# A change to a kernel

A Trainium2 kernel in raw Bass. Each change is traced through the code before it is run; then its result is given, and at the end why.

## The inputs

From the reference program:

~~~python
kernel_name = 'mk_conv_preact_d4_conv_nchw256_r4_dbd8c4'
~~~

The reference program's inputs, by name, type and shape:

~~~text
x: float32 [8, 64, 56, 56]
L0_conv_w1: float32 [12, 64]
L0_conv_b1: float32 [12]
L0_conv_w2: float32 [576, 12]
L0_conv_b2: float32 [576]
L0_conv_ws: float32 [9, 64]
L0_conv_bs: float32 [9]
L0_conv_fn_std: float32 [576]
L1_conv_Wq: float32 [8, 64]
L1_conv_bq: float32 [8]
L1_conv_Wk: float32 [8, 64]
L1_conv_bk: float32 [8]
L1_conv_Wv: float32 [64, 64]
L1_conv_bv: float32 [64]
L2_conv_weight: float32 [64, 64, 3, 3]
L2_conv_bias: float32 [64]
L3_conv_q_w: float32 [16, 64]
L3_conv_k_w: float32 [16, 64]
L3_conv_v_w: float32 [64, 64]
~~~

## The kernel

This version passes the check below. Parts that the changes do not touch are left out, as marked.

~~~python
from contextlib import ExitStack
import concourse.bass as bass
from concourse import mybir
F32 = mybir.dt.float32
F32R = mybir.dt.float32r
BF16 = mybir.dt.bfloat16
ALU = mybir.AluOpType
ACT = mybir.ActivationFunctionType
X = mybir.AxisListType.X
ds = bass.ds
B, C, H, W = 8, 64, 56, 56
P = 2 * C
GROUPS = B // 2
HW = H * W
ROWS = 8
CH = ROWS * W
NJ = HW // CH
PW = W + 2
PADDED = PW * (H + 2) + 4
TAPS = 9
MID = 12
CR = 8
DK = 16
GAIN_OVER_K = float(2.0 ** 0.5) / 3
THRESHOLD = 0.05
SP2 = 2 * PW
NSP = H // 2
PART = 2 * TAPS
PITCH = 32
QC = 128
NQ = -(-HW // QC)
KROWS = 6 * DK
QUART = CH // 4
BLK = 128
HWQ = -(-HW // BLK) * BLK
FINISH_STEP = 3
TILES = 2 * NJ
FIRST_TILES, PAIR_TILES = 4 * TILES, 7 * TILES
GROUP_TILES = FIRST_TILES + (NJ // 2) * PAIR_TILES
PSLOTS = 5
TAP_BANKS = 3
PE_TAPS = TAPS // 2 + 1
POOL_STEPS = 3
DVE_SUMS = (3, 7, 11, 15, 19, 23, 24)
TURN = 7
FRONT_XN = 7
FRONT_SF = 9
FRONT_ROOT = 18
TO_ACCP = 5
SPLIT_STEP = 19
ROWS_STEP = 21
FREE7 = range(8, SPLIT_STEP)
def plan_tiles():
    n, plan, held = SPLIT_STEP + 1, [], {4: 0, 5: 0, 7: 0}
    early, late = 3 * TILES, PAIR_TILES - 3 * TILES
    over = late - early
    steps = [i * n // early for i in range(early)]
# ... lines 58 to 61 left out
        bank = min(banks, key=lambda b: held[b])
# ... lines 63 to 65 left out
PLAN = plan_tiles()
COLS = {}
# ... lines 68 to 72 left out
WCOLS = _at
VEC = {"b2": (0, 9), "fn": (9, 18), "b1": (18, 19), "bk": (19, 20), "bq": (20, 21), "bv": (21, 22),
       "bc": (22, 23), "bs": (23, 32)}
VCOLS = 32
CST = {"ident": (0, P), "pair": (P, 2 * P), "half": (2 * P, 3 * P), "half8": (3 * P, 4 * P),
       "sel": (4 * P, (4 + TAPS) * P)}
CCOLS = (4 + TAPS) * P
def key_rows(j):
    return min(QC, HW - j * QC)
def pool_sums_upto(j):
    return sum(1 for i in range(max(j, 1) + 1) if i not in DVE_SUMS)
def dve_sums_upto(j):
    return sum(1 for i in range(j + 1) if i in DVE_SUMS)
POOL_SUMS = pool_sums_upto(NQ - 1)
NDVE = len(DVE_SUMS)
def tiles_at(step):
    return [i for i, (at, _, _) in enumerate(PLAN) if at == step]
def build(nc, x, w1t, b1, w2t, b2, wst, bs, fn, wq, bq, wkt, bk, wvt, bv, wc, bc, q3t, k3t, v3t, cst, out):
    with ExitStack() as ctx:
        def sb(name, shape, dt=F32):
            return ctx.enter_context(nc.sbuf_tensor(name, shape, dt))
        def sem(name):
            return ctx.enter_context(nc.semaphore(name))
        xin = sb("xin", [P, HW])
        xw = sb("xw", [P, HW])
        xnp = sb("xnp", [P, PADDED])
# ... lines 99 to 120 left out
        y1 = sb("y1", [2 * MID, 1])
        yf = sb("yf", [P, TAPS])
# ... lines 123 to 132 left out
        U = sb("U", [P, P])
# ... lines 134 to 136 left out
        VT = sb("VT", [QC, NQ, P])
# ... lines 138 to 144 left out
        SF = xnf[0:3 * PITCH, 0:HW // 2].bitcast(BF16)
# ... lines 146 to 155 left out
        PS = ctx.enter_context(nc.psum_tensor("PS", [P, 8, 512], F32))
        small = PS[:, 7, :]
        ACCB = 4
        OB = 6
        FB = 4
        SFB = 5
        front = PS[:, FB, :]
        sTb = PS[:, FB:SFB + 1, :].bitcast(BF16)
        rowb = PS[:, 7, :].bitcast(BF16)
        def pad_rows(t, r0, n, c0=0):
            return t[:, r0 * PW + c0:(r0 + n) * PW + c0].rearrange("p (r w) -> p r w", w=PW)[:, :, 0:W]
        def pad_rows_at(t, off, n):
            return t[:, ds(off, n * PW)].rearrange("p (r w) -> p r w", w=PW)[:, :, 0:W]
        def rows(ap):
            return ap.rearrange("p (r w) -> p r w", w=W)
        def wcol(name):
            return wz[:, COLS[name][0]:COLS[name][1]]
        def v(name, n=P):
            return vec[0:n, VEC[name][0]:VEC[name][1]]
# ... lines 175 to 183 left out
        dve_step = sem("dve_step")
# ... lines 185 to 192 left out
        xn_ready = [sem(f"xn_ready_{i}") for i in range(4)]
        mid_ready = sem("mid_ready")
        y1_ready = sem("y1_ready")
        y_ready = sem("y_ready")
# ... lines 197 to 201 left out
        sfp_ready = sem("sf_parts_ready")
# ... lines 203 to 209 left out
        l0_done = sem("l0_chunk_done")
# ... lines 211 to 243 left out
        recip = sem("reciprocals_ready")
# ... lines 245 to 250 left out
            def blk(name, a, n, p=cc):
                return wz[p, COLS[name][0] + a:COLS[name][0] + a + n]
# ... lines 253 to 265 left out
        LOADED = 16 * len(loads)
        FRONT_LINKS, LINKS = 23, 31
        block = ctx.enter_context(nc.Block())
        @block.sync
        def _(sp):
# ... lines 271 to 278 left out
            def spread(part):
                for h in range(2):
                    for dst, base, order in ((Qa, 2 * DK * h, (0, 0, 1, 0, 2, 1)),
                                             (Ka, 2 * DK * h + DK, (0, 1, 0, 2, 0, 1))):
                        for r in range(KROWS // DK):
                            if order[r] == part:
                                sp.dma_start(dst[DK * r:DK * r + DK, h, 0:HW],
                                             parts[base:base + DK, part, :]).then_inc(qk_loaded, 16)
            def store(g):
                with sp.Fori(0, NJ) as s:
                    sp.wait_ge(fin_done, NJ * g + s + 2)
                    sp.dma_start(out[g][:, ds(s * CH, CH)], xw[:, ds(s * CH, CH)]).then_inc(stored, 16)
            def group(g, last):
                for part, ready in enumerate((part_h, part_m, part_l)):
                    sp.wait_ge(ready, NJ * g + NJ)
                    spread(part)
                if not last:
                    sp.dma_start(xin[:, :], x[g + 1]).then_inc(x_loaded, 16)
                store(g)
# ... lines 298 to 301 left out
        def low_part(dve, g, j):
            c = slice(j * CH, (j + 1) * CH)
            dve.wait_ge(part_m, NJ * g + j + 1)
            nc.vector.tensor_tensor(parts[:, 2, c], rest[:, j, :], parts[:, 1, c],
                                    ALU.subtract).then_inc(part_l, 1)
        @block.vector
        def _(dve):
# ... lines 309 to 327 left out
            nc.vector.tensor_scalar(tneg, wcol("conv"), -THRESHOLD, None, ALU.is_lt)
            nc.vector.tensor_scalar(wcol("conv"), wcol("conv"), THRESHOLD, None, ALU.is_gt).then_inc(consts, 1)
            dve.wait_ge(consts, 1)
            nc.vector.tensor_tensor(wt[:, :], wcol("conv"), tneg, ALU.subtract).then_inc(consts, 1)
            wsv = wcol("ws").rearrange("p (h t) -> p h t", h=2)
            nc.vector.reduce_sum(wsm[:, 0:2], wsv, X)
# ... lines 334 to 337 left out
            nc.vector.scalar_tensor_tensor(out=v("bs"), in0=wsm[:, 2:3].to_broadcast([P, TAPS]),
                                           scalar=-1.0 / TAPS, in1=v("bs"), op0=ALU.mult,
                                           op1=ALU.add).then_inc(consts, 1)
            n = [0]
            def link(g, ins):
                n[0] += 1
                ins.then_inc(dve_step, 1)
                dve.wait_ge(dve_step, LINKS * g + n[0])
            def chunk_stats(src, j):
                return nc.vector.bn_stats(st6[:, j, :], src[:, j * CH:(j + 1) * CH])
            def mean_var(g, layer, last):
                link(g, last)
                nc.vector.memset(idle[:, :], 0.0)
                nc.vector.bn_aggr(mv[:, :], st6[:, :, :].rearrange("p a b -> p (a b)")).then_inc(gn_mean[layer], 1)
            def squares(g, layer, bank):
                dve.wait_ge(gn_pm[layer], g + 1)
                link(g, nc.vector.tensor_tensor(dm[:, :], mv[:, 0:1], bank[:, 0:1], ALU.subtract))
                nc.vector.scalar_tensor_tensor(out=sq[:, :], in0=dm[:, :], scalar=dm[:, :], in1=mv[:, 1:2],
                                               op0=ALU.mult, op1=ALU.add).then_inc(gn_sq[layer], 1)
            def var_eps(g, layer, bank):
                dve.wait_ge(gn_pv[layer], g + 1)
                nc.vector.tensor_scalar(ve[:, :], bank[:, 1:2], 1e-5, None, ALU.add).then_inc(gn_ve[layer], 1)
            def bias(g, layer, bank):
                dve.wait_ge(gn_rstd[layer], g + 1)
                nc.vector.scalar_tensor_tensor(out=nb[:, :], in0=bank[:, 0:1], scalar=-1.0, in1=rstd[:, :],
                                               op0=ALU.mult, op1=ALU.mult).then_inc(gn_nb[layer], 1)
            def stats(g, layer, last):
                mean_var(g, layer, last)
                squares(g, layer, small)
                var_eps(g, layer, small)
                bias(g, layer, small)
            def front_stats(g):
                n[0] = 0
                dve.wait_ge(x_loaded, 16 * g + 16)
                for i in range(NJ - 1):
                    chunk_stats(xin, i)
                mean_var(g, 0, chunk_stats(xin, NJ - 1))
            def front_bias(g):
                bias(g, 0, front)
                nc.vector.tensor_tensor(pooled[:, 0:1], dm[:, :], rstd[:, :], ALU.mult).then_inc(pooled_ready, 1)
            def front_mid(g):
                dve.wait_ge(mid_ready, g + 1)
                nc.vector.tensor_scalar(y1[:, :], front[0:2 * MID, 2:3], v("b1", 2 * MID), 0.0,
                                        ALU.add, ALU.max).then_inc(y1_ready, 1)
            def front_centre(g):
                dve.wait_ge(y_ready, g + 1)
                link(g, nc.vector.tensor_tensor(yf[:, :], front[:, 8:8 + TAPS], v("b2"), ALU.add))
                link(g, nc.vector.reduce_sum(ys[:, 0:1], yf[:, :], X))
                link(g, nc.vector.tensor_scalar(ys[:, 1:2], ys[:, 0:1], 1.0 / TAPS, None, ALU.mult))
                link(g, nc.vector.tensor_scalar(yf[:, :], yf[:, :], ys[:, 1:2], None, ALU.subtract))
                link(g, nc.vector.tensor_tensor(ysq[:, :], yf[:, :], yf[:, :], ALU.mult))
                link(g, nc.vector.reduce_sum(ys[:, 2:3], ysq[:, :], X))
                nc.vector.tensor_scalar(ys[:, 3:4], ys[:, 2:3], 1.0 / (TAPS - 1), None,
                                        ALU.mult).then_inc(yvar_ready, 1)
            def front_channel_filter(g):
                dve.wait_ge(ysd_ready, g + 1)
                link(g, nc.vector.tensor_scalar(ys[:, 5:6], ys[:, 4:5], 1e-10, None, ALU.add))
                link(g, nc.vector.reciprocal(ys[:, 0:1], ys[:, 5:6]))
                link(g, nc.vector.scalar_tensor_tensor(out=cf[:, :], in0=yf[:, :], scalar=ys[:, 0:1], in1=v("fn"),
                                                       op0=ALU.mult, op1=ALU.mult))
            def per_pixel(i):
                return sfs[:, i, :].unsqueeze(2).to_broadcast([SP2, 2 * NSP, TAPS])
            def front_sum_squares(g):
                dve.wait_ge(sfT_ready, g + 1)
                link(g, nc.vector.tensor_tensor(
                    sf[:, :, :], PS[0:SP2, SFB, 0:2 * NSP * TAPS].rearrange("p (n t) -> p n t", t=TAPS),
                    v("bs", SP2).unsqueeze(1).to_broadcast([SP2, 2 * NSP, TAPS]), ALU.add))
                link(g, nc.vector.tensor_tensor(sf2[:, :, :], sf[:, :, :], sf[:, :, :], ALU.mult))
                nc.vector.reduce_sum(sfs[:, 2, :], sf2[:, :, :], X).then_inc(sfvar_ready, 1)
            def front_parts(g):
                dve.wait_ge(sfsd_ready, g + 1)
                link(g, nc.vector.tensor_scalar(sfs[:, 0, :], sfs[:, 4, :], 1e-30, None, ALU.add))
                link(g, nc.vector.reciprocal(sfs[:, 1, :], sfs[:, 0, :]))
                link(g, nc.vector.scalar_tensor_tensor(out=sfs[:, 3, :], in0=sfs[:, 2, :], scalar=0.5 / (TAPS - 1),
                                                       in1=sfs[:, 1, :], op0=ALU.mult, op1=ALU.mult))
                link(g, nc.vector.scalar_tensor_tensor(out=sfs[:, 5, :], in0=sfs[:, 4, :], scalar=0.5,
                                                       in1=sfs[:, 3, :], op0=ALU.mult, op1=ALU.add))
                link(g, nc.vector.tensor_scalar(sfs[:, 0, :], sfs[:, 5, :], 1e-10, None, ALU.add))
                link(g, nc.vector.reciprocal(sfs[:, 3, :], sfs[:, 0, :]))
                link(g, nc.vector.scalar_tensor_tensor(out=sf[:, :, :], in0=sf[:, :, :], scalar=GAIN_OVER_K,
                                                       in1=per_pixel(3), op0=ALU.mult, op1=ALU.mult))
                sfv = sf[:, :, :].rearrange("p (n b) t -> p n (b t)", b=2)
                sf2v = sf2[:, :, :].rearrange("p (n b) t -> p n (b t)", b=2)
                link(g, nc.vector.tensor_copy(sfp[:, :, 0, 0:PART], sfv))
                link(g, nc.vector.tensor_tensor(sf2v, sfv, sfp[:, :, 0, 0:PART], ALU.subtract))
                link(g, nc.vector.tensor_copy(sfp[:, :, 1, 0:PART], sf2v))
                nc.vector.tensor_tensor(sfp[:, :, 2, 0:PART], sf2v, sfp[:, :, 1, 0:PART],
                                        ALU.subtract).then_inc(sfp_ready, 1)
                assert n[0] == FRONT_LINKS, n[0]
            def group(g, more):
                n[0] = FRONT_LINKS
                def tap(j, t):
                    k = NJ * g + j
                    dve.wait_ge(tap_ready, TAPS * k + t + 1)
                    if t % 2 == 0:
                        dve.wait_ge(tap_added, PE_TAPS * k + t // 2 + 1)
                    elif t < 7:
                        dve.wait_ge(pool_step, POOL_STEPS * k + (1 if t < 5 else 3))
                    else:
                        dve.wait_ge(pooltaps, k + 1)
                    nc.vector.scalar_tensor_tensor(
                        out=rows(prod[:, t, :]), in0=rows(PS[:, t % TAP_BANKS, 0:CH]), scalar=cf[:, t:t + 1],
                        in1=pad_rows_at(xnp, j * (ROWS * PW) + (t // 3) * PW + t % 3, ROWS),
                        op0=ALU.mult, op1=ALU.mult).then_inc(prod_ready, 1)
                def l0_sum(j):
                    dve.wait_ge(tap_added, PE_TAPS * (NJ * g + j + 2))
                    dve.wait_ge(pooltaps, NJ * g + j + 2)
                    dve.wait_ge(stored, 16 * (NJ * g + 1))
                    nc.vector.tensor_tensor(xw[:, ds(j * CH, CH)], PS[:, ACCB, 0:CH], pu[:, 2, :],
                                            ALU.add).then_inc(l0_done, 1)
                for t in range(TAPS):
                    tap(0, t)
                with dve.Fori(1, NJ) as j:
                    for t in range(TAPS):
                        if t == 3:
                            l0_sum(j - 1)
                        tap(j, t)
                l0_sum(NJ - 1)
                dve.wait_ge(l0_done, NJ * g + NJ + 1)
                for i in range(NJ - 1):
                    chunk_stats(xw, i)
                stats(g, 1, chunk_stats(xw, NJ - 1))
                nc.vector.tensor_tensor(pooled[:, 1:2], dm[:, :], rstd[:, :], ALU.mult).then_inc(pooled_ready, 1)
                dve.wait_ge(km_ps, g + 1)
                link(g, nc.vector.tensor_tensor(km[:, 0:1], small[0:2 * CR, 20:21], v("bk", 2 * CR), ALU.add))
                nc.vector.tensor_tensor(km[:, 1:2], km[:, 0:1], v("bq", 2 * CR), ALU.mult).then_inc(km_ready, 1)
                dve.wait_ge(u_ps, g + 1)
                link(g, nc.vector.tensor_copy(uc[:, :], small[:, 21:23]))
                nc.vector.tensor_scalar(U[:, :], halfm, uc[:, 0:1], None, ALU.mult).then_inc(U_ready, 1)
                def l1_add(j):
                    dve.wait_ge(gated_ready, NJ * g + j + 1)
                    nc.vector.tensor_tensor(xw[:, j * CH:(j + 1) * CH], xw[:, j * CH:(j + 1) * CH],
                                            gated[:, j % 2, :], ALU.add).then_inc(l1_done, 1)
                for j in range(NJ):
                    dve.wait_ge(att_ready, NJ * g + j + 1)
                    if j >= 2:
                        dve.wait_ge(l1_done, NJ * g + j - 1)
                    nc.vector.scalar_tensor_tensor(out=gated[:, j % 2, :], in0=PS[:, j % 3, 0:CH], scalar=v("bv"),
                                                   in1=att[:, j % 2, :], op0=ALU.add,
                                                   op1=ALU.mult).then_inc(gated_ready, 1)
                    if j >= 2:
# ... lines 479 to 487 left out
                for j in range(NJ):
                    dve.wait_ge(xn_ready[2], NJ * g + j + 1)
                    nc.vector.tensor_tensor(pad_rows(xl, ROWS * j + 1, ROWS, 1), pad_rows(xnp, ROWS * j + 1, ROWS, 1),
                                            pad_rows(xh, ROWS * j + 1, ROWS, 1).bitcast(F32),
                                            ALU.subtract).then_inc(xl_ready, 1)
                for j in range(NJ):
                    c = slice(j * CH, (j + 1) * CH)
                    dve.wait_ge(conv_ready, NJ * g + j + 1)
                    nc.vector.scalar_tensor_tensor(out=xw[:, c], in0=PS[:, j, 0:CH], scalar=v("bc"), in1=xw[:, c],
                                                   op0=ALU.add, op1=ALU.add).then_inc(l2_done, 1)
                    if j:
                        dve.wait_ge(l2_done, NJ * g + j)
# ... lines 500 to 511 left out
                def max_tile(i, base, bank):
                    dve.wait_ge(mx_ready, base + i + 1)
                    nc.vector.reduce_max(nmt[:, i // NJ, i % NJ:i % NJ + 1], PS[0:BLK, bank, 0:CH], X,
                                         negate=True).then_inc(mx_free, 1)
                def split_max(sidx, tiles, a, n):
                    def step(ins, k):
                        ins.then_inc(mxstep, 1)
                        dve.wait_ge(mxstep, 4 * sidx + k)
                    dve.wait_ge(mx_free, tiles + 1)
                    m, rest_ = nm[:, 0, 0:n], nm[:, 1, 0:n]
                    step(nc.vector.tensor_reduce(m, nmt[:, a:a + n, :], X, ALU.min), 1)
                    step(nc.vector.tensor_copy(mp[:, 0:n, 0], m), 2)
                    step(nc.vector.tensor_tensor(rest_, m, mp[:, 0:n, 0], ALU.subtract), 3)
                    step(nc.vector.tensor_copy(mp[:, 0:n, 1], rest_), 4)
                    nc.vector.tensor_tensor(mp[:, 0:n, 2], rest_, mp[:, 0:n, 1], ALU.subtract).then_inc(negm, 1)
                def reciprocals(sidx, i):
                    if i == 0:
                        dve.wait_ge(d_ready, sidx + 2)
                        dve.wait_ge(fin_done, sidx + 1)
                    ins = nc.vector.reciprocal(Rr[:, i * QUART:(i + 1) * QUART], PS[:, 7, i * QUART:(i + 1) * QUART])
                    if i == 3:
                        ins.then_inc(recip, 1)
                def front_at(j):
                    if j == 0:
                        front_stats(g + 1)
                    elif j == 3:
                        squares(g + 1, 0, front)
                    elif j == 4:
                        var_eps(g + 1, 0, front)
                    elif j == 6:
                        front_bias(g + 1)
                    elif j == 8:
                        front_mid(g + 1)
                    elif j == 10:
                        front_centre(g + 1)
                    elif j == 12:
                        front_channel_filter(g + 1)
                    elif j == 16:
                        front_sum_squares(g + 1)
                    elif j == 20:
                        front_parts(g + 1)
                def superblock(sidx, half, base, first):
                    if half == 2:
                        assert n[0] == LINKS, n[0]
                    for j in range(NQ):
                        if half == 2 and more:
                            front_at(j)
                        if half < 2:
                            for i in tiles_at(NQ * half + j):
                                max_tile(i, base, PLAN[i][1])
                            if j == SPLIT_STEP:
                                if half == 0:
                                    split_max(sidx + 1, base + 3 * TILES, 0, 6)
                                else:
                                    split_max(sidx + 1, base + PAIR_TILES, 6, 8)
                        if FINISH_STEP <= j < FINISH_STEP + 4 and not first:
                            reciprocals(sidx - 1, j - FINISH_STEP)
                        if j in DVE_SUMS:
                            r = key_rows(j)
                            dve.wait_ge(exp_done, NQ * sidx + j + 1)
                            e = Pb[0:r, j % PSLOTS, :, :]
                            if j == DVE_SUMS[0]:
                                dve.wait_ge(d_ready, sidx + 1)
                                nc.vector.tensor_copy(accD[0:r, :, :], e).then_inc(psum_dve, 1)
                            else:
                                dve.wait_ge(psum_dve, NDVE * (sidx + 1) + dve_sums_upto(j) - 1)
                                nc.vector.tensor_tensor(accD[0:r, :, :], accD[0:r, :, :], e,
                                                        ALU.add).then_inc(psum_dve, 1)
                for i in range(FIRST_TILES):
                    max_tile(i, GROUP_TILES * g, 4 + i % 4)
                split_max(NJ * g, GROUP_TILES * g + FIRST_TILES, 0, 8)
                def pair_of(t, first):
                    base = GROUP_TILES * g + FIRST_TILES + PAIR_TILES * t
                    superblock(NJ * g + 2 * t, 0, base, first)
                    superblock(NJ * g + 2 * t + 1, 1, base, False)
                pair_of(0, True)
                with dve.Fori(1, NJ // 2) as t:
                    pair_of(t, False)
                superblock(NJ * g + NJ - 1, 2, 0, False)
                for i in range(4):
                    reciprocals(NJ * g + NJ - 1, i)
            front_stats(0)
            squares(0, 0, front)
            var_eps(0, 0, front)
            front_bias(0)
            front_mid(0)
            front_centre(0)
            front_channel_filter(0)
            front_sum_squares(0)
            front_parts(0)
            with dve.Fori(0, GROUPS - 1) as g:
                group(g, True)
            group(GROUPS - 1, False)
        @block.scalar
        def _(act):
            act.sem_inc(pv_done, PSLOTS)
            act.wait_ge(borders, 1)
            def normalise_chunk(dst, src, j, done):
                nc.scalar.activation(dst, rows(src[:, j * CH:(j + 1) * CH]), ACT.Identity,
                                     bias=nb[:, :], scale=rstd[:, :]).then_inc(done, 1)
            def padded(t, j):
                return pad_rows(t, ROWS * j + 1, ROWS, 1)
            def load_table(func):
                nc.scalar.activation(junk[:, 0:1], ones[:, 0:1], func)
            def front_normalise(g, j):
                if j == 0:
                    act.wait_ge(gn_nb[0], g + 1)
                normalise_chunk(padded(xnp, j), xin, j, xn_ready[0])
            def front_root(g):
                act.wait_ge(sfvar_ready, g + 1)
                nc.scalar.activation(sfs[:, 4, :], sfs[:, 2, :], ACT.Sqrt, scale=1.0 / (TAPS - 1)).then_inc(sfsd_ready, 1)
            def front_spatial_filter(g, j):
                act.wait_ge(sft_ready, NJ * g + j + 1)
                nc.scalar.activation(rows(SF[:, j * CH:(j + 1) * CH]), pad_rows(sTb[0:3 * PITCH, j % 2, :], 0, ROWS),
                                     ACT.Copy).then_inc(SF_ready, 1)
            def group(g, more):
                act.wait_ge(gn_nb[1], g + 1)
                for j in range(NJ):
                    normalise_chunk(padded(xnp, j), xw, j, xn_ready[1])
                act.wait_ge(U_ready, g + 1)
                for j in range(NJ):
                    act.wait_ge(l1_ps, NJ * g + j + 1)
                    if j >= 2:
                        act.wait_ge(gated_ready, NJ * g + j - 1)
                    nc.scalar.activation(att[:, j % 2, :], PS[:, 3 + j % 3, 0:CH], ACT.Sigmoid,
                                         bias=uc[:, 1:2]).then_inc(att_ready, 1)
                act.wait_ge(gn_nb[2], g + 1)
                for j in range(NJ):
                    src = rows(xw[:, j * CH:(j + 1) * CH])
                    nc.scalar.activation(pad_rows(xh, ROWS * j + 1, ROWS, 1), src, ACT.Identity,
                                         bias=nb[:, :], scale=rstd[:, :])
                    nc.scalar.activation(pad_rows(xnp, ROWS * j + 1, ROWS, 1), src, ACT.Identity,
                                         bias=nb[:, :], scale=rstd[:, :]).then_inc(xn_ready[2], 1)
                act.wait_ge(gn_nb[3], g + 1)
                for j in range(NJ):
                    normalise_chunk(rows(xnf[:, j * CH:(j + 1) * CH]), xw, j, xn_ready[3])
                def middle_part(j):
                    act.wait_ge(rest_h, NJ * g + j + 1)
                    nc.scalar.activation(parts[:, 1, j * CH:(j + 1) * CH], rest[:, j, :],
                                         ACT.Copy).then_inc(part_m, 1)
# ... lines 652 to 668 left out
                def max_rows(sidx, col, n):
                    act.wait_ge(mrow_ps, sidx + 1)
                    nc.scalar.activation(Qa[KROWS:KROWS + 3, :, ds(col, n * BLK)],
                                         rowb[KROWS:KROWS + 3, :].rearrange("p (h n) -> p h n", h=2)[:, :, 0:n * BLK],
                                         ACT.Copy).then_inc(mrow, 1)
                def exps(sidx, steps, odd, rows_of=None, front_of=None):
                    for j in steps:
                        r = key_rows(j)
                        act.wait_ge(st_ready, NQ * sidx + j + 1)
                        act.wait_ge(pv_done, NQ * sidx + j + 1)
                        i = (j - PSLOTS) % NQ
                        if i in DVE_SUMS:
                            act.wait_ge(psum_dve, NDVE * (sidx + (j >= PSLOTS)) + dve_sums_upto(i))
                        else:
                            act.wait_ge(psum_pool, POOL_SUMS * (sidx + (j >= PSLOTS)) + pool_sums_upto(i))
                        b = 2 * ((j + odd) % 2)
                        nc.scalar.activation(Pb[0:r, j % PSLOTS, :, :], PS[0:r, b:b + 2, 0:CH],
                                             ACT.Exp).then_inc(exp_done, 1)
                        if j == ROWS_STEP + 2 and rows_of:
                            max_rows(sidx + 1, *rows_of)
                        if front_of is not None:
                            if FRONT_XN <= j < FRONT_XN + NJ:
                                front_normalise(front_of, j - FRONT_XN)
                            if j == FRONT_ROOT:
                                front_root(front_of)
                def copy_output(sidx):
                    act.wait_ge(pv_done, NQ * (sidx + 1) + PSLOTS)
                    act.wait_ge(fin_done, sidx + 1)
                    nc.scalar.activation(Osb[:, :], PS[:, OB, 0:CH], ACT.Copy).then_inc(ocopy, 1)
                max_rows(NJ * g, 0, 4)
                exps(NJ * g, range(0, TURN), 0)
                with act.Fori(0, NJ // 2) as t:
                    n = NJ * g + 2 * t
                    exps(n, range(TURN, NQ), 0, (2 * CH * t + 4 * BLK, 3))
                    exps(n + 1, range(0, 1), 1)
                    copy_output(n)
                    exps(n + 1, range(1, NQ), 1, (2 * CH * t + 2 * CH, 4))
                    exps(n + 2, range(0, 1), 0)
                    copy_output(n + 1)
                    exps(n + 2, range(1, TURN), 0)
                exps(NJ * g + NJ - 1, range(TURN, NQ), 0, None, g + 1 if more else None)
                if more:
                    for j in range(NJ):
                        front_spatial_filter(g + 1, j)
                copy_output(NJ * g + NJ - 1)
            for j in range(NJ):
                front_normalise(0, j)
            front_root(0)
            for j in range(NJ):
                front_spatial_filter(0, j)
            with act.Fori(0, GROUPS - 1) as g:
                group(g, True)
            group(GROUPS - 1, False)
        @block.gpsimd
        def _(pool):
# ... lines 724 to 728 left out
            STEPS = 2 * NJ
            def power(g, layer):
                pool.wait_ge(gn_ve[layer], g + 1)
                nc.gpsimd.tensor_tensor(rstd[:, :], ve[:, :], mhalf[:, :], ALU.pow).then_inc(gn_rstd[layer], 1)
            def channel_root(g):
                pool.wait_ge(yvar_ready, g + 1)
                nc.gpsimd.tensor_tensor(ys[:, 4:5], ys[:, 3:4], phalf[:, :], ALU.pow).then_inc(ysd_ready, 1)
            def group(g, more):
                with pool.Fori(0, NJ) as j:
                    k = NJ * g + j
                    pool.wait_ge(pooltaps, k + 1)
                    pool.wait_ge(prod_ready, TAPS * k + 4 + TAP_BANKS)
                    nc.gpsimd.tensor_tensor(pu[:, 0, :], prod[:, 1, :], prod[:, 3, :], ALU.add).then_inc(pool_step, 1)
                    pool.wait_ge(pool_step, POOL_STEPS * (k + 1) + 1)
                    nc.gpsimd.tensor_tensor(pu[:, 1, :], pu[:, 0, :], xin[:, ds(j * CH, CH)], ALU.add).then_inc(pool_step, 1)
                    pool.wait_ge(pool_step, POOL_STEPS * (k + 1) + 2)
                    pool.wait_ge(prod_ready, TAPS * k + 6 + TAP_BANKS)
                    nc.gpsimd.tensor_tensor(pu[:, 0, :], pu[:, 1, :], prod[:, 5, :], ALU.add).then_inc(pool_step, 1)
                    pool.wait_ge(pool_step, POOL_STEPS * (k + 1) + 3)
                    pool.wait_ge(prod_ready, TAPS * k + 8 + TAP_BANKS)
                    pool.wait_ge(l0_done, k + 1)
                    nc.gpsimd.tensor_tensor(pu[:, 2, :], pu[:, 0, :], prod[:, 7, :], ALU.add).then_inc(pooltaps, 1)
                power(g, 1)
                power(g, 2)
                power(g, 3)
                def finish(sidx, s):
                    pool.wait_ge(ocopy, sidx + 2)
                    pool.wait_ge(recip, sidx + 2)
                    nc.gpsimd.tensor_tensor(fin[:, :], Osb[:, :], Rr[:, :], ALU.mult).then_inc(fin_step, 1)
                    pool.wait_ge(fin_step, sidx + 1)
                    nc.gpsimd.tensor_tensor(xw[:, ds(s * CH, CH)], xw[:, ds(s * CH, CH)], fin[:, :],
                                            ALU.add).then_inc(fin_done, 1)
                def superblock(sidx, s, first, front=False):
                    for j in range(1, NQ):
                        if front and j == 5:
                            power(g + 1, 0)
                        if front and j == 12:
                            channel_root(g + 1)
                        if j not in DVE_SUMS:
                            pool.wait_ge(exp_done, NQ * sidx + j + 1)
                            if j == 1:
                                nc.gpsimd.tensor_tensor(accQ[:, :, :], Pb[:, 0, :, :], Pb[:, 1, :, :],
                                                        ALU.add).then_inc(psum_pool, 2)
                                continue
                            if j == TO_ACCP:
                                pool.wait_ge(d_ready, sidx + 1)
                            pool.wait_ge(psum_pool, POOL_SUMS * (sidx + 1) + pool_sums_upto(j) - 1)
                            nc.gpsimd.tensor_tensor((accQ if j < TO_ACCP else accP)[:, :, :],
                                                    (accQ if j <= TO_ACCP else accP)[:, :, :],
                                                    Pb[:, j % PSLOTS, :, :], ALU.add).then_inc(psum_pool, 1)
                        if j == FINISH_STEP + 5 and not first:
                            finish(sidx - 1, s - 1)
                superblock(NJ * g, 0, True)
                with pool.Fori(1, NJ - 1) as s:
                    superblock(NJ * g + s, s, False)
                superblock(NJ * g + NJ - 1, NJ - 1, False, more)
                finish(NJ * g + NJ - 1, NJ - 1)
# ... lines 786 to 791 left out
        def _(pe):
            mm = nc.tensor.matmul
            pe.sem_inc(tap_added, PE_TAPS)
            pe.sem_inc(l0_done, 1)
            pe.wait_ge(consts, 4)
            pe.wait_ge(w_loaded, LOADED)
            def pair_mean(g, layer, bank):
                pe.wait_ge(gn_mean[layer], g + 1)
                mm(bank[:, 0:1], pair, mv[:, 0:1], start=True, stop=True).then_inc(gn_pm[layer], 1)
            def pair_var(g, layer, bank):
                pe.wait_ge(gn_sq[layer], g + 1)
                mm(bank[:, 1:2], pair, sq[:, :], start=True, stop=True).then_inc(gn_pv[layer], 1)
            def front_mid(g):
                pe.wait_ge(pooled_ready, 2 * g + 1)
                mm(front[0:2 * MID, 2:3], wcol("w1"), pooled[:, 0:1], start=True, stop=True).then_inc(mid_ready, 1)
            def front_channel_filter(g):
                pe.wait_ge(y1_ready, g + 1)
                for t in range(TAPS):
                    last = mm(front[:, 8 + t:9 + t], wcol("w2")[0:2 * MID, t * P:(t + 1) * P], y1[:, :],
                              start=True, stop=True)
                last.then_inc(y_ready, 1)
            def front_spatial_filter(g, j):
                pe.wait_ge(xn_ready[0], NJ * g + j + 1)
                for i in range(4 * j, 4 * j + 4):
                    last = mm(PS[0:SP2, SFB, i * PART:(i + 1) * PART], xnp[:, (2 * i + 1) * PW + 1:(2 * i + 3) * PW + 1],
                              wcol("ws"), start=True, stop=True)
                if j == NJ - 1:
                    last.then_inc(sfT_ready, 1)
            def front_transpose(g, j):
                if j == 0:
                    pe.wait_ge(sfp_ready, g + 1)
                if j >= 2:
                    pe.wait_ge(SF_ready, NJ * g + j - 1)
                for i in range(4):
                    last = nc.tensor.transpose(sTb[0:3 * PITCH, j % 2, i * SP2:(i + 1) * SP2],
                                               sfp[:, 4 * j + i, :, :].rearrange("p a b -> p (a b)"),
                                               identb[0:SP2, 0:SP2])
                last.then_inc(sft_ready, 1)
            def group(g, more):
                def pair_stats(layer):
                    pair_mean(g, layer, small)
                    pair_var(g, layer, small)
                def spread_tap(j, t):
                    k = NJ * g + j
                    pe.wait_ge(prod_ready, TAPS * k + t + 1)
                    mm(PS[:, t % TAP_BANKS, 0:CH], selb[:, t, :], SF[:, ds(j * CH, CH)],
                       start=True, stop=True).then_inc(tap_ready, 1)
                def add_tap(j, t):
                    k = NJ * g + j
                    pe.wait_ge(prod_ready, TAPS * k + t + 1 + TAP_BANKS)
                    if t == 0:
                        pe.wait_ge(l0_done, k + 1)
                    mm(PS[:, ACCB, 0:CH], identf, prod[:, t, :], start=(t == 0),
                       stop=(t == TAPS - 1)).then_inc(tap_added, 1)
                def taps(j, first):
                    for t in range(TAPS):
                        spread_tap(j, t)
                        if t in (1, 2) and not first:
                            add_tap(j - 1, 4 + 2 * t)
                        if t in (4, 6, 8):
                            add_tap(j, t - 4)
                pe.wait_ge(SF_ready, NJ * (g + 1))
                taps(0, True)
                with pe.Fori(1, NJ) as j:
                    taps(j, False)
                add_tap(NJ - 1, TAPS - 3)
                add_tap(NJ - 1, TAPS - 1)
                pair_stats(1)
                pe.wait_ge(pooled_ready, 2 * g + 2)
                mm(small[0:2 * CR, 20:21], wcol("wk"), pooled[:, 1:2], start=True, stop=True).then_inc(km_ps, 1)
                pe.wait_ge(km_ready, g + 1)
                mm(small[:, 21:22], wcol("wq")[0:2 * CR], km[:, 0:1], start=True, stop=True)
                mm(small[:, 22:23], half8[0:2 * CR], km[:, 1:2], start=True, stop=True).then_inc(u_ps, 1)
                for j in range(NJ):
                    pe.wait_ge(xn_ready[1], NJ * g + j + 1)
                    if j == 0:
                        pe.wait_ge(U_ready, g + 1)
# ... lines 869 to 871 left out
                    mm(PS[:, j % 3, 0:CH], wcol("wv"), xnj, start=True, stop=True)
                    mm(PS[:, 3 + j % 3, 0:CH], U[:, :], xnj, start=True, stop=True).then_inc(l1_ps, 1)
                pair_stats(2)
                def convolve(j, need):
                    pe.wait_ge(xl_ready, NJ * g + need)
                    for src in (xh, xl):
                        for t in range(TAPS):
                            last = mm(PS[:, j, 0:CH], wt[:, t * P:(t + 1) * P],
                                      pad_rows_at(src, j * (ROWS * PW) + (t // 3) * PW + t % 3, ROWS),
                                      start=(src is xh and t == 0), stop=(src is xl and t == TAPS - 1))
                    last.then_inc(conv_ready, 1)
                with pe.Fori(0, NJ - 1) as j:
                    convolve(j, j + 2)
                convolve(NJ - 1, NJ)
                pair_stats(3)
                for j in range(NJ):
                    pe.wait_ge(xn_ready[3], NJ * g + j + 1)
                    mm(PS[0:4 * DK, j, 0:CH], wcol("qk3"), xnf[:, j * CH:(j + 1) * CH],
                       start=True, stop=True).then_inc(qk_ps, 1)
                for j in range(NQ):
# ... lines 892 to 896 left out
                    if j % 4 == 3 or j == NQ - 1:
                        last.then_inc(v_ps, 1)
                def max_tile(i, base, bank, left, col):
                    blk, h, t = i // TILES, i // NJ % 2, i % NJ
                    pe.wait_ge(mx_free, base + left + 1)
                    mm(PS[0:BLK, bank, 0:CH], Qa[0:KROWS, h, ds(col + blk * BLK, BLK)],
                       Ka[0:KROWS, h, t * CH:(t + 1) * CH], start=True, stop=True).then_inc(mx_ready, 1)
                def max_rows(sidx, n):
                    pe.wait_ge(negm, sidx + 1)
                    for i in range(2 * n):
                        at = (i % 2) * 4 * BLK + (i // 2) * BLK
                        last = nc.tensor.transpose(rowb[KROWS:KROWS + 3, at:at + BLK], mp[:, i, :], identb[:, :])
                    last.then_inc(mrow_ps, 1)
                def scores(k, s, h):
                    j = k % NQ
                    r = key_rows(j)
                    ins = mm(PS[0:r, 2 * (k % 2) + h, 0:CH], Ka[0:KROWS + 3, h, j * QC:j * QC + r],
                             Qa[0:KROWS + 3, h, ds(s * CH, CH)], start=True, stop=True)
                    if h == 1:
                        ins.then_inc(st_ready, 1)
                def denominators(sidx):
                    pe.wait_ge(psum_pool, POOL_SUMS * (sidx + 2))
                    pe.wait_ge(psum_dve, NDVE * (sidx + 2))
                    for h in range(2):
                        mm(PS[C * h:C * h + C, 7, 0:CH], ones[:, :], accP[:, h, :], start=True, stop=False)
                        last = mm(PS[C * h:C * h + C, 7, 0:CH], ones[:, :], accD[:, h, :], start=False, stop=True)
                    last.then_inc(d_ready, 1)
                def front_at(j):
                    if j == 2:
                        pair_mean(g + 1, 0, front)
                    elif j == 3:
                        pair_var(g + 1, 0, front)
                    elif j == 7:
                        front_mid(g + 1)
                    if j == 9:
                        front_channel_filter(g + 1)
                    if FRONT_SF <= j < FRONT_SF + NJ:
                        front_spatial_filter(g + 1, j - FRONT_SF)
                def superblock(s, half, base, col, first):
                    sidx = NJ * g + s
                    seen7 = False
                    for j in range(NQ):
                        k = NQ * (half % 2) + j
                        tiles = [] if half == 2 else tiles_at(k)
                        def next_tile(seen7):
                            if tiles:
                                i = tiles.pop(0)
                                if PLAN[i][1] == 7 and not seen7:
                                    pe.wait_ge(recip, sidx + 1)
                                    seen7 = True
                                max_tile(i, base, PLAN[i][1], PLAN[i][2], col)
                            return seen7
                        pe.wait_ge(exp_done, NQ * sidx + j + 1)
                        if j == 0:
                            pe.wait_ge(ocopy, sidx + 1)
                        for h in range(2):
                            last = mm(PS[C * h:C * h + C, OB, 0:CH], VT[:, j, C * h:C * h + C],
                                      Pb[:, j % PSLOTS, h, :], start=(j == 0), stop=(j == NQ - 1))
                        last.then_inc(pv_done, 1)
                        for h in range(2):
                            if j < NQ - 2 or half < 2:
                                if j == NQ - 2 and h == 0:
                                    pe.wait_ge(mrow, sidx + 2)
                                scores(k + 2, s + (j >= NQ - 2), h)
                            seen7 = next_tile(seen7)
                        while tiles:
                            seen7 = next_tile(seen7)
                        if j == FINISH_STEP - 1 and not first:
                            denominators(sidx - 1)
                        if half == 2 and more:
                            front_at(j)
                        if j == ROWS_STEP and half < 2:
                            max_rows(sidx + 1, 3 + half)
                def pair_of(t, first):
                    base = GROUP_TILES * g + FIRST_TILES + PAIR_TILES * t
                    col = 2 * CH * t + 4 * BLK
                    superblock(2 * t, 0, base, col, first)
                    superblock(2 * t + 1, 1, base, col, False)
# ... lines 975 to 979 left out
                pe.wait_ge(mrow, NJ * g + 1)
                for j in range(2):
                    for h in range(2):
                        scores(j, 0, h)
                pair_of(0, True)
                with pe.Fori(1, NJ // 2) as t:
                    pair_of(t, False)
                superblock(NJ - 1, 2, 0, 0, False)
                denominators(NJ * g + NJ - 1)
                if more:
                    for j in range(NJ):
                        front_transpose(g + 1, j)
            pair_mean(0, 0, front)
            pair_var(0, 0, front)
            front_mid(0)
            for j in range(NJ):
                front_spatial_filter(0, j)
            front_channel_filter(0)
            for j in range(NJ):
                front_transpose(0, j)
            with pe.Fori(0, GROUPS - 1) as g:
                group(g, True)
# ... lines 1002 to 1015 left out
def kernel(**inputs):
# ... lines 1017 to 1036 left out
    args = [nc.dram_tensor(k, w.shape, mybir.dt.from_np(w.dtype), kind="ExternalInput").ap()
            for k, w in arrays.items()]
    out = nc.dram_tensor("out", (GROUPS, P, HW), F32, kind="ExternalOutput").ap()
# ... lines 1040 to 1043 left out
~~~

## The check

Each version is built for the chip and then run in the instruction-level simulator with its race detector on. The run must end, and the outputs must be finite and agree with the reference within bounds. A version can fail by a data race, a semaphore race, a deadlock, NaN or inf, wrong values, a read of memory that it has not written, or a refusal by the build. The simulator fills memory that was never written with NaN and refuses most reads of bytes that still belong to an earlier tile.

## Change 1, to the kernel above

~~~diff
--- before.py
+++ after.py
@@ -44,8 +44,9 @@
 DVE_SUMS = (3, 7, 11, 15, 19, 23, 24)
 TURN = 7
 FRONT_XN = 7
-FRONT_SF = 9
-FRONT_ROOT = 18
+FRONT_SF = 8
+FRONT_TR = (20, 20, 21, 22, 23, 24, 24)
+FRONT_ROOT = 16
 TO_ACCP = 5
 SPLIT_STEP = 19
 ROWS_STEP = 21
@@ -381,7 +382,7 @@
                                         ALU.add, ALU.max).then_inc(y1_ready, 1)
             def front_centre(g):
                 dve.wait_ge(y_ready, g + 1)
-                link(g, nc.vector.tensor_tensor(yf[:, :], front[:, 8:8 + TAPS], v("b2"), ALU.add))
+                link(g, nc.vector.tensor_tensor(yf[:, :], small[:, 8:8 + TAPS], v("b2"), ALU.add))
                 link(g, nc.vector.reduce_sum(ys[:, 0:1], yf[:, :], X))
                 link(g, nc.vector.tensor_scalar(ys[:, 1:2], ys[:, 0:1], 1.0 / TAPS, None, ALU.mult))
                 link(g, nc.vector.tensor_scalar(yf[:, :], yf[:, :], ys[:, 1:2], None, ALU.subtract))
@@ -395,6 +396,7 @@
                 link(g, nc.vector.reciprocal(ys[:, 0:1], ys[:, 5:6]))
                 link(g, nc.vector.scalar_tensor_tensor(out=cf[:, :], in0=yf[:, :], scalar=ys[:, 0:1], in1=v("fn"),
                                                        op0=ALU.mult, op1=ALU.mult))
+                assert n[0] == FRONT_LINKS, n[0]
             def per_pixel(i):
                 return sfs[:, i, :].unsqueeze(2).to_broadcast([SP2, 2 * NSP, TAPS])
             def front_sum_squares(g):
@@ -423,7 +425,6 @@
                 link(g, nc.vector.tensor_copy(sfp[:, :, 1, 0:PART], sf2v))
                 nc.vector.tensor_tensor(sfp[:, :, 2, 0:PART], sf2v, sfp[:, :, 1, 0:PART],
                                         ALU.subtract).then_inc(sfp_ready, 1)
-                assert n[0] == FRONT_LINKS, n[0]
             def group(g, more):
                 n[0] = FRONT_LINKS
                 def tap(j, t):
@@ -449,13 +450,15 @@
                     tap(0, t)
                 with dve.Fori(1, NJ) as j:
                     for t in range(TAPS):
-                        if t == 3:
+                        if t == 4:
                             l0_sum(j - 1)
                         tap(j, t)
+                dve.wait_ge(l0_done, NJ * (g + 1))
+                for i in range(NJ - 2):
+                    chunk_stats(xw, i)
                 l0_sum(NJ - 1)
+                chunk_stats(xw, NJ - 2)
                 dve.wait_ge(l0_done, NJ * g + NJ + 1)
-                for i in range(NJ - 1):
-                    chunk_stats(xw, i)
                 stats(g, 1, chunk_stats(xw, NJ - 1))
                 nc.vector.tensor_tensor(pooled[:, 1:2], dm[:, :], rstd[:, :], ALU.mult).then_inc(pooled_ready, 1)
                 dve.wait_ge(km_ps, g + 1)
@@ -542,14 +545,14 @@
                         front_bias(g + 1)
                     elif j == 8:
                         front_mid(g + 1)
-                    elif j == 10:
+                    elif j == 15:
+                        front_sum_squares(g + 1)
+                    elif j == 18:
+                        front_parts(g + 1)
+                    elif j == 19:
                         front_centre(g + 1)
-                    elif j == 12:
+                    elif j == 22:
                         front_channel_filter(g + 1)
-                    elif j == 16:
-                        front_sum_squares(g + 1)
-                    elif j == 20:
-                        front_parts(g + 1)
                 def superblock(sidx, half, base, first):
                     if half == 2:
                         assert n[0] == LINKS, n[0]
@@ -595,10 +598,10 @@
             var_eps(0, 0, front)
             front_bias(0)
             front_mid(0)
+            front_sum_squares(0)
+            front_parts(0)
             front_centre(0)
             front_channel_filter(0)
-            front_sum_squares(0)
-            front_parts(0)
             with dve.Fori(0, GROUPS - 1) as g:
                 group(g, True)
             group(GROUPS - 1, False)
@@ -625,11 +628,14 @@
                 nc.scalar.activation(rows(SF[:, j * CH:(j + 1) * CH]), pad_rows(sTb[0:3 * PITCH, j % 2, :], 0, ROWS),
                                      ACT.Copy).then_inc(SF_ready, 1)
             def group(g, more):
+                load_table(ACT.Sigmoid)
                 act.wait_ge(gn_nb[1], g + 1)
-                for j in range(NJ):
+                for j in range(4):
                     normalise_chunk(padded(xnp, j), xw, j, xn_ready[1])
                 act.wait_ge(U_ready, g + 1)
                 for j in range(NJ):
+                    if j + 3 < NJ and j:
+                        normalise_chunk(padded(xnp, j + 3), xw, j + 3, xn_ready[1])
                     act.wait_ge(l1_ps, NJ * g + j + 1)
                     if j >= 2:
                         act.wait_ge(gated_ready, NJ * g + j - 1)
@@ -689,6 +695,9 @@
                         if front_of is not None:
                             if FRONT_XN <= j < FRONT_XN + NJ:
                                 front_normalise(front_of, j - FRONT_XN)
+                            for i in range(NJ):
+                                if FRONT_TR[i] == j - 1:
+                                    front_spatial_filter(front_of, i)
                             if j == FRONT_ROOT:
                                 front_root(front_of)
                 def copy_output(sidx):
@@ -709,7 +718,8 @@
                 exps(NJ * g + NJ - 1, range(TURN, NQ), 0, None, g + 1 if more else None)
                 if more:
                     for j in range(NJ):
-                        front_spatial_filter(g + 1, j)
+                        if FRONT_TR[j] == NQ - 1:
+                            front_spatial_filter(g + 1, j)
                 copy_output(NJ * g + NJ - 1)
             for j in range(NJ):
                 front_normalise(0, j)
@@ -762,7 +772,7 @@
                     for j in range(1, NQ):
                         if front and j == 5:
                             power(g + 1, 0)
-                        if front and j == 12:
+                        if front and j == 21:
                             channel_root(g + 1)
                         if j not in DVE_SUMS:
                             pool.wait_ge(exp_done, NQ * sidx + j + 1)
@@ -807,7 +817,7 @@
             def front_channel_filter(g):
                 pe.wait_ge(y1_ready, g + 1)
                 for t in range(TAPS):
-                    last = mm(front[:, 8 + t:9 + t], wcol("w2")[0:2 * MID, t * P:(t + 1) * P], y1[:, :],
+                    last = mm(small[:, 8 + t:9 + t], wcol("w2")[0:2 * MID, t * P:(t + 1) * P], y1[:, :],
                               start=True, stop=True)
                 last.then_inc(y_ready, 1)
             def front_spatial_filter(g, j):
@@ -848,8 +858,8 @@
                         spread_tap(j, t)
                         if t in (1, 2) and not first:
                             add_tap(j - 1, 4 + 2 * t)
-                        if t in (4, 6, 8):
-                            add_tap(j, t - 4)
+                        if t in (5, 7, 8):
+                            add_tap(j, {5: 0, 7: 2, 8: 4}[t])
                 pe.wait_ge(SF_ready, NJ * (g + 1))
                 taps(0, True)
                 with pe.Fori(1, NJ) as j:
@@ -928,10 +938,14 @@
                         pair_var(g + 1, 0, front)
                     elif j == 7:
                         front_mid(g + 1)
-                    if j == 9:
+                    elif j == 17:
+                        pe.wait_ge(recip, NJ * g + NJ)
                         front_channel_filter(g + 1)
                     if FRONT_SF <= j < FRONT_SF + NJ:
                         front_spatial_filter(g + 1, j - FRONT_SF)
+                    for i in range(NJ):
+                        if FRONT_TR[i] == j:
+                            front_transpose(g + 1, i)
                 def superblock(s, half, base, col, first):
                     sidx = NJ * g + s
                     seen7 = False
@@ -986,9 +1000,6 @@
                     pair_of(t, False)
                 superblock(NJ - 1, 2, 0, 0, False)
                 denominators(NJ * g + NJ - 1)
-                if more:
-                    for j in range(NJ):
-                        front_transpose(g + 1, j)
             pair_mean(0, 0, front)
             pair_var(0, 0, front)
             front_mid(0)
~~~

### Trace

1. Hunks, in order.
 - Constants: FRONT_SF 9 to 8, FRONT_ROOT 18 to 16, new FRONT_TR (20,20,21,22,23,24,24).
 - `front_centre` reads `small[:, 8:17]` (bank 7) instead of `front` (bank 4); the link assert moves.
 - DVE taps: `l0_sum(j - 1)` at t==4; layer 1 chunk statistics split around `l0_sum(NJ - 1)`.
 - DVE front steps: sum_squares 15, parts 18, centre 19, channel_filter 22; prologue reordered alike.
 - ACT: Sigmoid table load, layer 1 normalise split 4+3, SF copies inside `exps`.
 - Pool: `channel_root` at step 21.
 - PE: w2 products to bank 7 at step 17 behind a `recip` wait; adds 0, 2, 4 after spreads 5, 7, 8; transposes at FRONT_TR steps, tail loop removed.

2. Is the link count still right? Front stats 1, squares 1, sum_squares 2, parts 10, centre 6, channel filter 3: 23 = FRONT_LINKS. Channel filter is now last in both orders, so the moved assert holds. `dve_step` values follow trace order, which is issue order.

3. Bank 7 at step 17, g=0: `denominators(5)` writes it at PE step 2, and DVE reciprocals(5) read it at steps 3 to 6. `finish(sidx)` waits `recip >= sidx + 2`, so reciprocals(5) brings recip to 7. The new wait is `NJ * g + NJ` = 7. The read is finished before the write. The earlier row transposes in bank 7 were read by ACT before `mrow`, which PE waited on before the scores of this superblock.

4. Can `denominators(6)` overwrite columns 8:17 before DVE reads them? It waits `psum_dve >= NDVE * (sidx + 2)`, which needs the sum of step 24. DVE reads the columns at step 19 under a link. Closed. Bank 7 also has no max tile in half 2 (`tiles = [] if half == 2`). In the prologue the next bank 7 writer is `pair_mean(g, 1, small)`, behind a DVE semaphore.

5. Banks 4 and 5. PE steps 8..14 write bank 5; DVE step 8 reads bank 4 column 2, so the banks differ. DVE reads bank 5 in sum_squares, before `sfp_ready`. The transposes start behind `pe.wait_ge(sfp_ready, g + 1)`. By then no DVE read of bank 4 or 5 remains, because centre reads bank 7 now. Transpose 2 reuses bank 4 after SF_ready reaches 7(g+1)+1, meaning copy 0 is done; the others follow the same rule.

6. Does the front form a cycle?
 - PE step 8 spatial filter 0 needs the normalise of ACT step 7. Spatial filter 6 at PE step 14 needs ACT step 13.
 - DVE 15 needs `sfT_ready` of PE 14, which needs exp 14. ACT's root after exp 16 needs DVE 15; scores for 16 were issued in PE 14 ahead of `front_at`.
 - DVE 18 needs ACT 16. DVE 19 needs PE 17, which needs exp 17, y1_ready (DVE 8) and recip (DVE 6). Exp 17 needs the Pool sum 12, now free of the root.
 - Pool 21 needs yvar from DVE 19; it comes after sum 20, hence exp 20, which needs DVE sum 15. DVE 22 needs Pool 21. Exps 22 and 23 need Pool sums 17 and 18, and exp 24 needs DVE sum 19; none needs DVE 22.
 No cycle.

7. SF copies: `FRONT_TR[i] == j - 1` gives copies 0,1 at ACT 21, 2 at 22, 3 at 23, 4 at 24; copies 5,6 run after the loop (NQ-1 = 24). PE 21 transposes 2 and needs copy 0; PE 22 needs copy 1; PE 23 needs copy 2; PE 24 needs copies 3 and 4. Copy 4 needs transpose 4 of PE 23. Each copy runs once, the sum is 7, and `taps` waits `SF_ready >= NJ * (g + 1)`. No cycle here either.

8. SF is a view of `xnf` and is now written while the last superblock runs. Who else uses those bytes then? Printed superblock code reads Ka, Qa, VT, Pb, accQ, accP, accD, not xnf. The declaration of xnf is left out, so an alias cannot be judged.

9. Taps on PE: spreads 0,1, add(j-1,6), 2, add(j-1,8), 3,4,5, add 0, 6,7, add 2, 8, add 4. Five adds per chunk, order 0,2,4,6,8 kept, so `tap_added` thresholds name the same adds. add 0 waits `l0_done >= k + 1`: l0_sum(k-1), which DVE now runs after tap(j,3). Tap 3 needs spread 3, which is before add 0. l0_sum(j-1) needs add(j-1,8), which follows spread 2. Spread 5 needs product 2. Middle trip j=3 runs; for j=0 the initial l0_done of 1 serves.

10. Pool beside it: chunk k-1's last step waits `l0_done >= k`, i.e. l0_sum(k-2). l0_sum(k-1) waits pooltaps k+1. Tap 3 needs only Pool's first step of k-1. `pu[:, 2, :]` is rewritten only after l0_done k+1. Closed. For the last trip, adds 6 and 8 of chunk 6 come after the loop and satisfy l0_sum(6).

11. Statistics: after the loop l0_done is 1+7g+6 = 7(g+1), exactly the new wait, covering xw chunks 0..5. Chunks 0..4, then 5, read written data; chunk 6 reads after 7g+8. `st6` has its other six slots before the linked last one.

12. ACT layer 1: chunks 0..3, then j=1,2,3 bring 4,5,6. PE matmul j needs chunk j, and ACT iteration j waits l1_ps j+1, so chunk j is ready beforehand. Could `l1_add(j)` overwrite xw before its normalise? It needs att j, issued after normalise j on ACT, a strict FIFO per the Trainium skill's TensorE page; att's completion semaphore covers it. nb and rstd change only with layer 2 statistics, after all att. PSUM guard lines 869 to 871 are left out but the change does not touch them.

13. Table load: `junk` is written by ACT only in the printed lines. The write of `ones` is left out; ACT has by then passed gn_nb[0], downstream of PE's `consts >= 4`. Identity between Sigmoids is harmless: the ScalarE page says cheap functions are filler in every set, and loads are placed per activation.

14. Prologue: PE's channel filter needs only y1_ready, before the transposes; DVE parts needs ACT's root; centre finds y_ready. No cycle.

15. No fault found. The riskiest new access is the w2 product write into bank 7, closed by `pe.wait_ge(recip, NJ * g + NJ)`, followed by the psum_dve wait in `denominators`. The residue is the unseen placement of xnf. The forecast is a pass.

Verdict before the run: it passes the check (chance of passing: 84 in 100).

### Result

The version passed the check.

## Why change 1 passed

A near version failed with a data race:

~~~text
PsumBankConflict: PSUM bank conflict (core 0): PE WRITE(PS) and the earlier DVE READ(PS) both use PSUM bank 4, partitions 0-31, and nothing orders them: the earlier instruction is DVE instruction #51 and engine PE is only synchronized with DVE instructions through #50.
Prior Instruction I-295 : DVE TensorTensor wait:S[y_ready]>=1 out=[dt.float32@yf_set:[[9, 128], [1, 9]]] in=[dt.float32@PS_set+2056:[[4096, 128], [1, 9]], dt.float32@vec_set:[[32, 128], [1, 9]]] op=AluOpType.add  update:S[dve_step]++1
[cut]
~~~

From that version to this one:

~~~diff
--- before.py
+++ after.py
@@ -383,5 +383,5 @@
             def front_centre(g):
                 dve.wait_ge(y_ready, g + 1)
-                link(g, nc.vector.tensor_tensor(yf[:, :], front[:, 8:8 + TAPS], v("b2"), ALU.add))
+                link(g, nc.vector.tensor_tensor(yf[:, :], small[:, 8:8 + TAPS], v("b2"), ALU.add))
                 link(g, nc.vector.reduce_sum(ys[:, 0:1], yf[:, :], X))
                 link(g, nc.vector.tensor_scalar(ys[:, 1:2], ys[:, 0:1], 1.0 / TAPS, None, ALU.mult))
@@ -818,5 +818,5 @@
                 pe.wait_ge(y1_ready, g + 1)
                 for t in range(TAPS):
-                    last = mm(front[:, 8 + t:9 + t], wcol("w2")[0:2 * MID, t * P:(t + 1) * P], y1[:, :],
+                    last = mm(small[:, 8 + t:9 + t], wcol("w2")[0:2 * MID, t * P:(t + 1) * P], y1[:, :],
                               start=True, stop=True)
                 last.then_inc(y_ready, 1)
@@ -940,4 +940,5 @@
                         front_mid(g + 1)
                     elif j == 17:
+                        pe.wait_ge(recip, NJ * g + NJ)
                         front_channel_filter(g + 1)
                     if FRONT_SF <= j < FRONT_SF + NJ:
~~~

The place most easily broken is PSUM bank 4. `front_parts` now runs ahead of `front_centre` on DVE, so `sfp_ready`, the first transpose's explicit wait, no longer follows the read of the w2 products. Bank 4 holds both `front` and the first half of `sTb`. What keeps this right is moving the products to `small[:, 8 + t:9 + t]` and the read to `small[:, 8:8 + TAPS]`, in bank 7.

The near version kept both in `front`. Its message names DVE #51, reading `PS_set+2056` after `y_ready>=1`: 4 × 512 + 8, the first add of `front_centre(0)`. PE is synchronized only through #50, by the printed order the instruction that raises `sfp_ready`. The PE write is cut from the message; likely it is `front_transpose(0, 0)`. In the kernel before the change, centre preceded parts, so `sfp_ready` covered that read.

In bank 7, `pe.wait_ge(recip, NJ * g + NJ)` puts the write after `reciprocals(5)` (g = 0). `denominators(6)` then waits for `psum_dve` 56, which includes the sum of step 24, after the linked read at step 19.

The deciding rule is in the message and the PSUM skill page: two engines' accesses to one bank and quadrant must be ordered, even at different columns.

On a chip. No chip run of this version is shown, and a pass in the simulator leaves that open.

The trace in hindsight. The forecast was right. Step 5 decided it: transposes start behind `sfp_ready`, and no DVE read of bank 4 remains "because centre reads bank 7 now". Steps 3 and 4 close the new bank 7 use; their recip value 7 rests on a starting increment inferred from `finish`. Recounted: 23 links, `l0_done` 7(g+1) after the loop, SF copies 5 and 6 after the `exps` loop. Step 15 calls the bank 7 write the riskiest; the near run's failure was in bank 4, which step 5 had already covered. Steps 8, 12 and 13 lean on left-out lines: the placement of `xnf`, the layer 1 PSUM guards and the writer of `ones`. The pass settles these for the simulator's check only.

To carry over. When a reordering moves a PSUM read behind the instruction whose semaphore releases a later writer on another engine, check that the read's bank and quadrants are no longer shared with that writer, or that another wait orders the two. If the data moves to another bank, trace that bank's previous reader and next writer too.
